# A change to a kernel

A Trainium2 kernel in raw Bass. Each change is traced through the code before it is run; then its result is given, and at the end why.

## The inputs

From the reference program:

~~~python
kernel_name = 'mk_macaron_d1_jaxref_r8_d86179'
_drawn_inputs = setup_inputs
def setup_inputs(seed: int=0):
    np.random.seed(seed)
    _w = jnp.asarray
    def _L0_attn_setup():
        import jax, jax.numpy as jnp
        import numpy as np
        import math
        D_MODEL, D_C, D_R, NH = (128, 128, 32, 16)
        HD = D_MODEL // NH
        B, T = (2, 256)
        def _rope_tables(T, d_R):
            inv_freq = 1.0 / 10000.0 ** (jnp.arange(0, d_R, 2, dtype=jnp.float32) / d_R)
            t = jnp.arange(T, dtype=jnp.float32)
            freqs = jnp.outer(t, inv_freq)
            return (jnp.cos(freqs), jnp.sin(freqs))
        def _rotary_apply(x, cos, sin):
            d = x.shape[-1]
            x1, x2 = (x[..., :d // 2], x[..., d // 2:])
            return jnp.concatenate([x1 * cos - x2 * sin, x2 * cos + x1 * sin], axis=-1)
        key = jax.random.key(seed)
        ks = jax.random.split(key, 8)
        s = lambda fan_in: 1.0 / math.sqrt(fan_in)
        return {'x': jax.random.normal(ks[0], (B, T, D_MODEL), jnp.float32), 'W_kv_down': jax.random.normal(ks[1], (D_MODEL, D_C), jnp.float32) * s(D_MODEL), 'W_k_up': jax.random.normal(ks[2], (D_C, D_MODEL), jnp.float32) * s(D_C), 'W_v_up': jax.random.normal(ks[3], (D_C, D_MODEL), jnp.float32) * s(D_C), 'W_q': jax.random.normal(ks[4], (D_MODEL, D_MODEL), jnp.float32) * s(D_MODEL), 'W_q_rope': jax.random.normal(ks[5], (D_MODEL, D_R), jnp.float32) * s(D_MODEL), 'W_k_rope': jax.random.normal(ks[6], (D_C, D_R), jnp.float32) * s(D_C), 'W_o': jax.random.normal(ks[7], (D_MODEL, D_MODEL), jnp.float32) * s(D_MODEL)}
    _L0_attn_in = _L0_attn_setup()
    def _L0_ffn_setup():
        import jax, jax.numpy as jnp
        import numpy as np
        TOP_K = 8
        NUM_EXPERTS = 32
        CAPACITY = 128
        key = jax.random.key(seed)
        k1, k2, k3, k4 = jax.random.split(key, 4)
        B, S, H, E, F = (2, 128, 128, NUM_EXPERTS, 96)
        return {'hidden_states': jax.random.normal(k1, (B, S, H), dtype=jnp.float32), 'gate_weight': jax.random.normal(k2, (E, H), dtype=jnp.float32) * 0.02, 'gate_up_proj': jax.random.normal(k3, (E, 2 * F, H), dtype=jnp.float32) * 0.02, 'down_proj': jax.random.normal(k4, (E, H, F), dtype=jnp.float32) * 0.02}
    _L0_ffn_in = _L0_ffn_setup()
    _d = {'L0_attn_x': _L0_attn_in['x'], 'L0_attn_W_kv_down': _L0_attn_in['W_kv_down'], 'L0_attn_W_k_up': _L0_attn_in['W_k_up'], 'L0_attn_W_v_up': _L0_attn_in['W_v_up'], 'L0_attn_W_q': _L0_attn_in['W_q'], 'L0_attn_W_q_rope': _L0_attn_in['W_q_rope'], 'L0_attn_W_k_rope': _L0_attn_in['W_k_rope'], 'L0_attn_W_o': _L0_attn_in['W_o'], 'L0_ffn_gate_weight': _L0_ffn_in['gate_weight'], 'L0_ffn_gate_up_proj': _L0_ffn_in['gate_up_proj'], 'L0_ffn_down_proj': _L0_ffn_in['down_proj']}
    _x0 = _d['L0_attn_x']
    _d['L0_attn_x'] = jax.random.normal(jax.random.fold_in(jax.random.key(seed), 1), (2, 1024, 128), dtype=_x0.dtype)
    del _x0
    return _d
def setup_inputs(seed=0):
    import zlib
    import numpy as np
    out = dict(_drawn_inputs(seed))
    spreads = {}
    factors = {'L0_ffn_gate_weight': 8.0, 'L0_ffn_gate_up_proj': 8.0, 'L0_ffn_down_proj': 8.0}
    for name, (base, spread) in spreads.items():
        noise = np.random.default_rng([zlib.crc32(name.encode()), seed]).standard_normal(out[name].shape)
        drawn = base * np.exp(spread * noise) if base else spread * noise
        out[name] = jnp.asarray(drawn.astype(out[name].dtype))
    for name, factor in factors.items():
        out[name] = (out[name] * factor).astype(out[name].dtype)
    return out
~~~

## The kernel

This version passes the check below. Parts that the changes do not touch are left out, as marked.

~~~python
from contextlib import ExitStack
import numpy as np
import concourse.bass as bass
from concourse import mybir
F32 = mybir.dt.float32
F32R = mybir.dt.float32r
BF16 = mybir.dt.bfloat16
ALU = mybir.AluOpType
ACT = mybir.ActivationFunctionType
AX = mybir.AxisListType
P = 128
B, T, D = 2, 1024, 128
N = B * T
NT = N // P
TB = T // P
NH, HD, DR = 16, 8, 32
E, F, TOPK, CAP = 32, 96, 8, 128
CE = 4
NCH = E // CE
BANK = 512
NPAIR = NH // 2
# ... lines 22 to 27 left out
UNROUTED = 4096.0
MASKED = -1e30
LOWEST = -3e38
TAKEN = -1e38
NG = 4
TG = NT // NG
LEAST = CAP * E // TOPK // P + 1
NEAR = (LEAST + 1) * P
RING = 2
# ... lines 37 to 39 left out
STEPS = [(0, 0), (0, 1), (1, 0), (0, 2), (1, 1), (0, 3), (1, 2), (1, 3), (1, 7), (1, 6), (1, 5), (1, 4)]
# ... lines 41 to 43 left out
NS = len(STEPS)
# ... lines 45 to 49 left out
        nq = BANK // w if BANK % w == 0 else 1
        UNITS += [(jt, o, w, q, nq) for q in range(0, 4, nq)]
EARLYU = sum(1 for u in UNITS if u[0] < BANK // P)
NU = len(UNITS)
# ... lines 54 to 59 stand in the diff
    return m if m < TURNED else m + 1
def unit_at(s):
    return s if s < TURNED else s - 1
SHARE = [4, 3, 4, 3, 4, 3, 4, 4, 3, 3, 3, 0]
LASTU = max(n for n in range(NS) if SHARE[n])
LATE = OPENS[1]
TH = BANK // P
# ... lines 67 to 73 stand in the diff
NOPES = [(0, 0), (1, 0), (0, 2), (1, 2), (0, 1), (1, 1), (0, 3), (1, 3)]
ASM = [(side, c, h) for side in range(2) for h in range(2) for c in range(N // BANK)]
ASMBANK = ((2, 3, 4, 5), (0, 6, 7, 2), (3, 4, 5, 1), (0, 6, 7, 2))
NB = 6
# ... lines 78 to 80 left out
def build(nc, x_in, w_kv_down, w_k_up, w_v_up, w_q, w_q_rope, w_k_rope, w_o,
# ... lines 82 to 87 left out
    def flat(a):
        return a.rearrange("p a b -> p (a b)")
# ... lines 90 to 93 left out
    with ctx:
        guT_d = nc.dram_tensor("guT_d", [NCH, P, CE * 2 * F], F32).ap()
        dnT_d = nc.dram_tensor("dnT_d", [NCH, F, CE * D], F32).ap()
        kn_d = nc.dram_tensor("kn_d", [2, NH * HD, N], F32).ap()
        qn_d = nc.dram_tensor("qn_d", [2, NH * HD, N], F32).ap()
        x = sb("x", [P, NT, D])
        xn = sb("xn", [P, NT, D])
        xnT = sb("xnT", [D, N])
        sq = sb("sq", [P, 4, P])
        ident = sq[:, 0, :]
# ... lines 104 to 109 left out
        gate_n = sb("gate_n", [E, D])
        gateT = sb("gateT", [D, E])
# ... lines 112 to 119 left out
        wat = sb("wat", [P, 5, D])
# ... lines 121 to 130 left out
        dns = [sb(f"dns{p}", [F, CE, D]) for p in range(RING)]
# ... lines 132 to 134 left out
        xp = sb("xp", [P, NT, 3, D], BF16, moe)
        rem = [sb(f"rem{g}", [P, TG, D], F32, moe) for g in range(NG)]
        lg = sb("lg", [P, NT, E], F32, moe)
# ... lines 138 to 142 left out
        rep = sb("rep", [P, NT, E], F32, moe)
        maskb = sb("maskb", [P, NT, E], BF16, moe)
# ... lines 145 to 195 left out
        attn = xn
        ps = ctx.enter_context(nc.psum_tensor("ps", [P, 8, BANK], F32))
# ... lines 198 to 205 left out
        stat_done, moments, var_ready, sd_ready, rstd_ready, xn_ready = (
            sem(n) for n in ("stat_done", "moments", "var_ready", "sd_ready", "rstd_ready", "xn_ready"))
        turned, xnT_ready, logits_done = sem("turned"), sem("xnT_ready"), sem("logits_done")
        part0, rem1, part1, split_done = sem("part0"), sem("rem1"), sem("part1"), sem("split_done")
        lg_copied, soft, exp_done, weigh_step, pr_ready, info_step, info_ready, top8, replaced, routed, unrouted = (
            sem(n) for n in ("lg_copied", "soft", "exp_done", "weigh_step", "pr_ready", "info_step", "info_ready", "top8", "replaced",
# ... lines 212 to 220 left out
        placed, combined, y_closed, yT_ready, y_turned, added = (
            sem(n) for n in ("placed", "combined", "y_closed", "yT_ready", "y_turned", "added"))
# ... lines 223 to 238 left out
        scores_done, probs_ready, pv_done, oS_ready, o_turned, oden_ready, attn_ready, wo_done, out_s = (
            sem(n) for n in ("scores_done", "probs_ready", "pv_done", "oS_ready", "o_turned", "oden_ready", "attn_ready",
# ... lines 241 to 247 left out
        def _(e):
# ... lines 249 to 256 left out
            def store_weights(c):
                e.wait_ge(w_copied, 2 * c + 4)
                e.dma_start(guT_d[c], flat3(gus[c][:, :, :, :])).then_inc(w_stored, 16)
                e.dma_start(dnT_d[c], flat(dns[c][:, :, :])).then_inc(w_stored, 16)
# ... lines 261 to 265 left out
            for n, w in enumerate((w_kv_down, w_k_up, w_v_up, w_q, w_o)):
                e.dma_start(wat[:, n, :], w).then_inc(watt_in, 16)
# ... lines 268 to 274 left out
            e.wait_ge(added, NG + RING)
# ... lines 276 to 279 left out
            def store_nope(u):
# ... lines 281 to 284 left out
                for r, src in enumerate(parts):
                    e.dma_start(dst[r, :, piece(c)], raw(src[:, :])).then_inc(nope_stored[u], 16)
# ... lines 287 to 290 left out
            def stage_pair(pair, p, part):
                for h in range(2):
                    rows = bass.ds((pair * 2 + h) * HD, HD)
                    cols = slice(part * B * BANK, (part + 1) * B * BANK)
# ... lines 295 to 299 left out
            def pair_step(pair, p, half):
                stage_shift(pair + 1, 1 - p, 0)
                e.wait_ge(scores_done, pair * 2 * NS + 2 * EARLY + 2)
                stage_pair(pair + RING, p, 0)
                stage_shift(pair + 1, 1 - p, 1)
                e.wait_ge(scores_done, (pair + 1) * 2 * NS)
# ... lines 306 to 314 left out
            ring_loop(e, pair_step, 0, NPAIR - RING - 1)
            for j in range(HALFQ):
                stage_shift(NPAIR - 1, 1, j)
            e.wait_ge(added, 2 * NG + RING)
            for c in range(RING, NCH):
                e.dma_start(flat3(gus[c][:, :, :, :]), guT_d[c]).then_inc(w_back[c - RING], 16)
                e.dma_start(flat(dns[c][:, :, :]), dnT_d[c]).then_inc(w_back[c - RING], 16)
            for i, g in enumerate(YORDER):
                b, r = g * TG // TB, g * TG % TB
                e.wait_ge(added, 2 * NG + i + 1 + RING)
# ... lines 325 to 327 left out
        def _(e):
# ... lines 329 to 335 left out
            e.sem_inc(attn_ready, 2)
# ... lines 337 to 346 left out
            e.wait_ge(consts_in, 32)
            e.tensor_copy(beforeb[:, :], sq[:, 1, :]).then_inc(bf_consts, 1)
            def split(k):
                for q in range(2):
# ... lines 351 to 357 stand in the diff
                    e.tensor_tensor(xp[:, t, 2, :], rem[g][:, :, :], xp[:, t, 1, :], ALU.subtract).then_inc(split_done, 1)
            e.wait_ge(iota_in, 16)
            e.tensor_copy(iotab[:, :], iota_s[:, 0:P]).then_inc(bf_consts, 1)
            split(0)
            e.tensor_copy(identb[:, :], sq[:, 0, :]).then_inc(bf_consts, 1)
            e.tensor_copy(maskQ, sq[:, 3, :]).then_inc(bf_consts, 1)
            e.tensor_scalar(minus[:, :], ident, -1.0, None, ALU.mult).then_inc(table_const, 1)
# ... lines 365 to 375 left out
            e.wait_ge(xn_ready, 2 * NT)
# ... lines 377 to 384 left out
            def stage_values(pair, p):
                e.wait_ge(pv_done, NS * (pair + 1))
                e.tensor_copy(Vst[p][:, :, :, 0:HD], V[:, :, bass.ds(pair * 2, 2), :]).then_inc(vst_ready, 1)
            def causal(pair, p):
                for n in DIAG:
                    j, kt = STEPS[n]
                    lo = kt * P - j * BANK
                    for b in range(B):
                        e.wait_ge(probs_ready, pair * 2 * NS + 2 * n + b + 1 + RING)
                        block = probs[n % RING][:, 2 * b:2 * b + 2, lo:lo + P]
                        e.affine_select(block, block, [[0, 2], [1, P]], ALU.is_ge, zero, base=0, channel_multiplier=-1).then_inc(masked, 1)
                    if n == DIAG[2] and pair + 1 < NPAIR:
                        stage_values(pair + 1, 1 - p)
            for k, (side, c, h) in enumerate(ASM):
                if h == 0:
# ... lines 400 to 405 left out
                    for to in range(2):
                        e.tensor_copy(st[1][to][0:ROPE3, piece(c)], st[0][0][0:ROPE3, piece(c)]).then_inc(rope_copied, 1)
# ... lines 408 to 410 left out
            for pair in range(NPAIR):
                causal(pair, pair % RING)
            e.wait_ge(vst_ready, NPAIR)
            e.wait_ge(wo_done, 1)
            split(1)
        @blk.scalar
        def _(e):
# ... lines 418 to 421 left out
            e.sem_inc(xnT_ready, RING)
# ... lines 423 to 426 left out
            def root(m, i):
                g = ORDER[m][i]
                t = slice(g * TG, (g + 1) * TG)
# ... lines 430 to 438 stand in the diff
                    if after and g >= 1:
# ... lines 440 to 452 stand in the diff
            def info_high(k):
                e.wait_ge(pr_ready, k + 1)
                e.activation(info[:, 2, :, :], pr[:, :, :], ACT.Copy).then_inc(info_step, 1)
            def info_mid(k):
                e.wait_ge(info_step, 3 * k + 2)
                e.activation(info[:, 3, :, :], wr[:, :, :], ACT.Copy).then_inc(info_step, 1)
            def experts(k):
                def gather_out(c, p):
                    e.wait_ge(gathered, k * NCH + c + 1)
                    e.wait_ge(gu_done, k * NCH + c + 1)
                    e.activation(flat(bufT[p][:, :, :]), ps[:, 0, :], ACT.Copy).then_inc(bufT_ready, 1)
                def step(c, p, h=0, first=False, last=False):
                    e.wait_ge(gu_done, k * NCH + c + 1 + RING)
                    e.wait_ge(silu_step, 2 * (k * NCH + c) + 1)
                    e.activation(flat(th[:, :, :]), ps[0:F, 1, :], ACT.Tanh, scale=0.5).then_inc(th_ready, 1)
                    if first and k == 0:
                        copy_weights(6)
                    if not last:
# ... lines 471 to 474 left out
                    for q in range(CE):
                        ins = e.activation(eoh[p][:, q, :], ps[:, 1, q * D:(q + 1) * D], ACT.Copy, scale=wslot[p][:, q:q + 1])
# ... lines 477 to 484 left out
                step(NCH - 1, 1, last=True)
                for i, j in enumerate(YORDER):
# ... lines 487 to 490 left out
                    e.activation(yT[:, j * BANK:(j + 1) * BANK], ps[:, 4 + j, :], ACT.Copy).then_inc(yT_ready, 1)
            def copy_weights(c):
                e.wait_ge(gu_turned, c + 1)
                e.activation(gus[c][:, :, :, :].rearrange("p (g e) s f -> p g (e s f)", g=2), ps[:, 4:6, 0:CE * F], ACT.Copy).then_inc(w_copied, 1)
                e.wait_ge(w_turned, c + 1)
                e.activation(flat(dns[c][:, :, :]), ps[0:F, 6, :], ACT.Copy).then_inc(w_copied, 1)
            root(0, 0)
            e.wait_ge(gate_turned, 1)
            e.activation(gateT[:, :], ps[:, 2, 0:E], ACT.Copy).then_inc(gate_copied, 1)
            root(0, 1)
            turned_out(0, 0)
            root(0, 2)
            first_part(0, 0)
            turned_out(0, 1)
            root(0, 3)
            copy_logits(0, 0)
            table_for(ACT.Exp)
            first_part(0, 1)
            copy_weights(0)
            turned_out(0, 2)
# ... lines 511 to 525 left out
            for c in range(NC):
                rows = slice(c * DR, (c + 1) * DR)
                e.activation(stacked[rows, :], sq[rows, 0, rows], ACT.Copy).then_inc(units_stacked, 1)
            for g in range(NG):
                root(1, g)
            e.wait_ge(w_stored, 32 * (NCH - RING))
            def compressed(i):
                c = YORDER[i]
                e.wait_ge(ckv_done, i + 1)
                e.activation(ckvT[:, c * BANK:(c + 1) * BANK], ps[:, 2 + i % RING, :], ACT.Copy).then_inc(ckvT_ready, 1)
            transposed(1, after=compressed)
            def low_high(side):
                e.wait_ge(low_done, side + 1)
                e.activation(lh[side][:, :], ps[:, side, :], ACT.Copy).then_inc(lowh_ready, 1)
            def rope_high(side):
                e.wait_ge(rsum_ready, side + 1)
                e.activation(rh[side][:, :], ra[side][:, :], ACT.Copy).then_inc(hi_ready, 1)
            def assembled(k):
                side, c, h = ASM[k]
                e.wait_ge(asm_done, k + 1)
                e.activation((Qst, Kst)[side][0][h][0:ROWS, piece(c)], ps[0:ROWS, ASMBANK[k // NC][c], :], ACT.Copy).then_inc(asm_act, 1)
            def nope_high(u):
# ... lines 548 to 550 left out
                e.activation(nh[u % NB][:, :], ps[:, u % NC, :], ACT.Copy).then_inc(nh_ready, 1)
            def nope_low(u):
                e.wait_ge(rest_done, u + 1)
                e.activation(nl[u % NB][:, :], ps[:, u % NC, :], ACT.Copy).then_inc(nl_ready, 1)
# ... lines 555 to 567 left out
            for g in range(NG):
                e.wait_ge(v_done, g + 1)
                e.activation(V[:, TG * g:TG * (g + 1), :, :].rearrange("p a b c -> p (a b c)"), ps[:, g, :], ACT.Copy).then_inc(v_ready, 1)
            def copy_values(pair, j):
                e.wait_ge(pv_done, (pair + 2) * NS + CLOSES[j] + 1)
                e.wait_ge(o_turned, pair * 2 + j + 1)
                e.activation(oS[j][:, :], ps[:, 4 + j, :], ACT.Copy).then_inc(oS_ready, 1)
            def pair_step(pair, p, half, first=False):
                for n, (j, kt) in enumerate(STEPS):
                    lo = max(0, kt * P - j * BANK)
                    for b in range(B):
                        e.wait_ge(scores_done, pair * 2 * NS + 2 * n + b + 1)
                        if b == 0:
                            e.wait_ge(pv_done, (pair + 2) * NS + n + 1 - RING)
                        e.activation(probs[n % RING][:, 2 * b:2 * b + 2, lo:BANK], ps[:, 2 * b:2 * b + 2, lo:BANK],
                                     ACT.Exp, scale=SCALE).then_inc(probs_ready, 1)
                    if n == 0 and not first:
                        copy_values(pair - 1, 1)
                    if n == CLOSES[0] + 2:
                        copy_values(pair, 0)
# ... lines 588 to 608 stand in the diff
            first_part(1, 3)
            copy_logits(1, 3)
            exps(1)
            info_high(1)
# ... lines 613 to 615 left out
        def _(e):
            e.sem_inc(added, RING)
            def tiles(g):
                return range(g * TG, (g + 1) * TG)
            def group(g):
                return slice(g * TG, (g + 1) * TG)
# ... lines 622 to 628 stand in the diff
                e.tensor_tensor(x[:, group(g), :], x[:, group(g), :], ps[:, bank, :].rearrange("p (t d) -> p t d", d=D), ALU.add).then_inc(added, 1)
            def stat(m, i):
                if m == 0:
                    e.wait_ge(x_in_s[i], 16)
                else:
                    e.wait_ge(added, NG * (m - 1) + i + 1 + RING)
                for t in tiles(ORDER[m][i]):
                    e.bn_stats(stats[:, t, :], x[:, t, :]).then_inc(stat_done, 1)
            def moment(m, i):
                e.wait_ge(stat_done, NT * m + TG * (i + 1))
                for t in tiles(ORDER[m][i]):
                    e.bn_aggr(mv[:, t, :], stats[:, t, :]).then_inc(moments, 1)
            def variance(m, i):
                t = group(ORDER[m][i])
                e.wait_ge(moments, NT * m + TG * (i + 1))
                e.tensor_scalar(var[:, t], mv[:, t, 1], EPS, None, ALU.add).then_inc(var_ready, 1)
            def norm(m, i):
                g = ORDER[m][i]
                e.wait_ge(sd_ready, m * NG + i + 1)
                e.reciprocal(rstd[:, group(g)], sd[:, group(g)]).then_inc(rstd_ready, 1)
                e.wait_ge(rstd_ready, m * NG + i + 1)
                if m >= 1:
                    e.wait_ge(split_done, NG)
# ... lines 652 to 677 stand in the diff
            def active(k):
                a0 = 3 * k
                e.tensor_reduce(least[:, TG:NT], pos_of(k, 1, NG)[0:1], AX.X, ALU.min).then_inc(act_step, 1)
                e.wait_ge(act_step, a0 + 1)
                e.tensor_scalar(least[:, TG:NT], least[:, TG:NT], float(CAP), None, ALU.is_lt).then_inc(act_step, 1)
                e.wait_ge(act_step, a0 + 2)
                e.tensor_reduce(nactf[:, :], least[:, TG:NT], AX.X, ALU.add).then_inc(act_step, 1)
                e.wait_ge(act_step, a0 + 3)
                e.tensor_scalar(nact[:, :], nactf[:, :], float(TG), float(LEAST), ALU.add, ALU.max).then_inc(nact_ready, 1)
            def below_best(k):
                e.wait_ge(top8, (k + 1) * NT)
                e.tensor_tensor(ze[:, :, 0:E], lg[:, :, :], t8[:, :, 0:1].broadcast_to([P, NT, E]), ALU.subtract).then_inc(soft, 1)
                e.tensor_tensor(ze[:, :, E:E + TOPK], t8[:, :, :], t8[:, :, 0:1].broadcast_to([P, NT, TOPK]), ALU.subtract).then_inc(soft, 1)
            def weights(k):
                e.wait_ge(exp_done, k + 1)
                e.tensor_reduce(den[:, :], ze[:, :, E:E + TOPK], AX.X, ALU.add).then_inc(weigh_step, 1)
# ... lines 694 to 696 left out
                e.scalar_tensor_tensor(out=pr[:, :, :], in0=ze[:, :, 0:E], scalar=0.25, in1=wide_of(rden[:, :]), op0=ALU.mult, op1=ALU.mult).then_inc(pr_ready, 1)
            def weight_rest(k):
                e.wait_ge(info_step, 3 * k + 1)
                e.tensor_tensor(wr[:, :, :], pr[:, :, :], info[:, 2, :, :], ALU.subtract).then_inc(info_step, 1)
            def weight_last(k):
                e.wait_ge(info_step, 3 * k + 3)
                e.wait_ge(info_const, 2 * (k + 1))
                e.tensor_tensor(info[:, 4, :, :], wr[:, :, :], info[:, 3, :, :], ALU.subtract).then_inc(info_ready, 1)
# ... lines 705 to 710 left out
            def still_hots(c, p, first=0, last=STILL):
                for t in range(first, last):
                    hot(c, p, t).then_inc(still_ready, 1)
            def more_hots(c, p, n):
# ... lines 715 to 733 stand in the diff
                    e.wait_ge(bf_consts, 2)
                masked_positions(k, 0, 1)
                e.wait_ge(posm_ready, 2 * k + 1)
                still_hots(0, 0)
# ... lines 738 to 741 left out
            def experts(k):
                e.wait_ge(nact_ready, k + 1)
                n = e.value_load(nact[0:1, 0:1], min_val=LEAST, max_val=NT)
                def slots(c, p):
# ... lines 746 to 750 left out
                    e.scalar_tensor_tensor(out=tok[p][:, :], in0=idx[:, :, 1], scalar=float(P), in1=idx[:, :, 0],
                                           op0=ALU.mult, op1=ALU.add).then_inc(slot_step, 1)
                    e.tensor_tensor(wtmp[:, :], idx[:, :, 2], idx[:, :, 3], ALU.add).then_inc(slot_step, 1)
                    e.wait_ge(slot_step, 2 * u + 2)
                    e.tensor_tensor(wslot[p][:, :], wtmp[:, :], idx[:, :, 4], ALU.add).then_inc(slots_ready, 1)
# ... lines 756 to 766 left out
                def step(c, p):
                    u = k * NCH + c
                    last = c == NCH - 1
                    if last:
# ... lines 771 to 773 left out
                    e.scalar_tensor_tensor(out=flat(ga[:, :, :]), in0=flat(th[:, :, :]), scalar=1.0, in1=ps[0:F, 1, :],
                                           op0=ALU.add, op1=ALU.mult).then_inc(silu_step, 1)
                    e.wait_ge(silu_step, 2 * u + 2)
                    e.tensor_tensor(flat(hT[:, :, :]), flat(ga[:, :, :]), ps[0:F, 2, :], ALU.mult).then_inc(silu_step, 1)
                    if last:
# ... lines 779 to 784 left out
                    if not last:
                        slots(c + 1, 1 - p)
                    e.wait_ge(eoh_ready, u + 1)
                    for q in range(CE):
                        ins = e.scalar_tensor_tensor(out=eol[p][:, q, :], in0=ps[:, 1, q * D:(q + 1) * D], scalar=wslot[p][:, q:q + 1],
                                                     in1=eoh[p][:, q, :], op0=ALU.mult, op1=ALU.subtract)
# ... lines 791 to 804 left out
            def front(m):
                stat(m, 0)
                stat(m, 1)
                moment(m, 0)
                variance(m, 0)
                stat(m, 2)
                moment(m, 1)
                variance(m, 1)
                norm(m, 0)
                stat(m, 3)
                moment(m, 2)
                variance(m, 2)
                norm(m, 1)
                moment(m, 3)
                variance(m, 3)
                norm(m, 2)
# ... lines 821 to 835 left out
            def rotate(side):
                e.wait_ge(rope_done, side + 1)
                e.tensor_tensor(ra[side][:, :], ps[:, 4 + 2 * side, :], cs[:, 0, :], ALU.mult).then_inc(ra_ready, 1)
                if side:
                    e.wait_ge(rsum_ready, side)
                e.tensor_tensor(rb[:, :], ps[:, 5 + 2 * side, :], cs[:, 1, :], ALU.mult).then_inc(rb_ready, 1)
                e.wait_ge(ra_ready, side + 1)
                e.wait_ge(rb_ready, side + 1)
                e.tensor_tensor(ra[side][:, :], ra[side][:, :], rb[:, :], ALU.add).then_inc(rsum_ready, 1)
            def rope_low(side):
                e.wait_ge(hi_ready, side + 1)
                e.tensor_tensor(rl[side][:, :], ra[side][:, :], rh[side][:, :], ALU.subtract).then_inc(lo_ready, 1)
            def low_rest(side):
                e.wait_ge(lowh_ready, side + 1)
                e.tensor_tensor(ll[side][:, :], ps[:, side, :], lh[side][:, :], ALU.subtract).then_inc(lowl_ready, 1)
# ... lines 851 to 862 left out
            def maxima(pair, first, last, banks=RING):
                for m in range(first, last):
# ... lines 865 to 868 left out
                    to = mxh[0 if jt < TH else 1 + o // BANK][:, q:q + nq, jt % TH]
                    e.wait_ge(mscores_done, pair * NU + m + 1)
                    if nq == 1 and o + w == (jt + 1) * P:
                        if pair * NU + m >= RING:
                            e.wait_ge(mx_ready, pair * NU + m + 1)
                        e.tensor_tensor_reduce(summed[m % RING][:, 0:w], s, maskf[:, BANK - w:BANK], 1.0, LOWEST,
                                               ALU.add, ALU.max, to).then_inc(mx_ready, 1)
                    else:
                        e.tensor_reduce(to, s.rearrange("p (q k) -> p q k", k=w), AX.X, ALU.max).then_inc(mx_ready, 1)
            def shift(pair, j):
# ... lines 879 to 881 left out
                e.tensor_scalar(shf[j][:, :], ps[0:4 * TH, 7 - j, 0:P], -1.0, None, ALU.mult).then_inc(shf_ready, 1)
# ... lines 883 to 885 left out
            def normalise(pair, j):
# ... lines 887 to 889 left out
                e.wait_ge(attn_ready, u + 2)
                e.reciprocal(ord_[:, :, :], o[:, :, :, HD]).then_inc(oden_ready, 1)
                e.wait_ge(oden_ready, u + 1)
                for b in range(B):
                    dst = attn[:, b * TB + 4 * j:b * TB + 4 * j + 4, pair * 2 * HD:(pair + 1) * 2 * HD].rearrange("p t (h c) -> p t h c", h=2)
                    ins = e.tensor_tensor(dst, o[:, :, 2 * b:2 * b + 2, 0:HD],
                                          ord_[:, :, 2 * b:2 * b + 2].unsqueeze(3).broadcast_to([P, 4, 2, HD]), ALU.mult)
                ins.then_inc(attn_ready, 1)
            def attend(pair, first=False, last=False):
                if not last:
                    maxima(pair + 1, 0, BEFORE[1])
                if not first:
# ... lines 902 to 907 stand in the diff
                    normalise(pair, 0)
                    maxima(pair + 1, turned_at, NU)
                    join(pair + 1)
                    shift(pair + 1, 1)
            e.wait_ge(mask_const, 2)
            maxima(0, 0, NU, banks=4)
            join(0)
            shift(0, 1)
# ... lines 916 to 924 stand in the diff
                add(2, g)
        @blk.tensor
        def _(e):
# ... lines 928 to 932 left out
            e.sem_inc(pv_done, 2 * NS)
            e.sem_inc(oS_ready, 2)
            e.sem_inc(o_turned, 2)
            def idle_work(bank, times):
# ... lines 937 to 949 stand in the diff
                    turn(n, g, src)
                    if after and g >= 1:
# ... lines 952 to 964 stand in the diff
                idle_work(4, idle)
                e.wait_ge(nat_in[c % WRING], 32 * (c // WRING + 1))
                for q in range(2 * CE):
                    ins = e.transpose(ps[:, 4 + q // CE, (q % CE) * F:(q % CE + 1) * F], wgn[c % WRING][:, q, :], ident[0:F, 0:F])
                ins.then_inc(gu_turned, 1)
                e.wait_ge(w_copied, 2 * c + 2)
# ... lines 971 to 978 stand in the diff
                    e.matmul(ps[:, own, 0:TG * E], beforeb[:, :], flat(maskb[:, 0:TG, :]), start=True, stop=False, skip_group_check=True)
                    for t in range(TG - 1):
                        ins = e.matmul(ps[:, own, (t + 1) * E:TG * E].rearrange("p (t e) -> p t e", e=E), onesb[:, :],
                                       maskb[:, t:t + 1, :].broadcast_to([P, TG - 1 - t, E]), start=False, stop=t == TG - 2, skip_group_check=True)
                    ins.then_inc(pos_done, 1)
                    e.matmul(ps[:, rest, TG * E:], zerosb[:, 0:P], zerosb[:, TG * E:], start=True, stop=False, skip_group_check=True)
                else:
                    e.matmul(ps[:, rest, g * TG * E:(g + 1) * TG * E], beforeb[:, :], flat(maskb[:, g * TG:(g + 1) * TG, :]), start=False, stop=False, skip_group_check=True)
                for t in range(g * TG, (g + 1) * TG):
                    to = max(t + 1, TG)
                    if to < NT:
                        ins = e.matmul(ps[:, rest, to * E:].rearrange("p (t e) -> p t e", e=E), onesb[:, :],
                                       maskb[:, t:t + 1, :].broadcast_to([P, NT - to, E]), start=False, stop=t == NT - 2, skip_group_check=True)
                if g == NG - 1:
                    ins.then_inc(pos_done, 1)
            def experts(k):
# ... lines 995 to 997 left out
                def index(c, p, t, first=False, last=False):
                    for q in range(CE):
                        ins = e.matmul(ps[:, 3, q * 8:q * 8 + 5], onehot[p][:, bass.ds(t, 1), q, :].rearrange("p o c -> p (o c)"),
                                       info[:, :, bass.ds(t, 1), c * CE + q].rearrange("p w a -> p (w a)"),
                                       start=first and q == 0, stop=last, skip_group_check=True)
                    if last:
                        ins.then_inc(indexed, 1)
                def gather_tile(c, p, t, with_index, first=False, last=False):
                    for part in range(3):
                        ins = e.matmul(ps[:, 0, :], xp[:, bass.ds(t, 1), part, :].rearrange("p o d -> p (o d)"),
                                       onehot[p][:, bass.ds(t, 1), :, :].rearrange("p o e c -> p (o e c)"),
                                       start=first and part == 0, stop=last and part == 2, skip_group_check=True)
                    if last:
                        ins.then_inc(gathered, 1)
                    if with_index:
                        index(c, p, t, first, last)
# ... lines 1014 to 1021 left out
                def gather_more(c, p, with_index=True):
# ... lines 1023 to 1026 left out
                    gather_tile(c, p, n - 1, with_index, last=True)
                def find(c, p):
# ... lines 1029 to 1034 left out
                    index(c, p, n - 1, last=True)
                def turn_sums(i):
                    e.wait_ge(yT_ready, k * NC + i + 1)
                    e.wait_ge(added, 2 * k * NG + i + 1)
# ... lines 1039 to 1128 left out
            e.transpose(ps[:, 2, 0:E], gate_n[:, :], ident[0:E, 0:E]).then_inc(gate_turned, 1)
# ... lines 1130 to 1152 left out
            def compress(i):
                c = YORDER[i]
                e.wait_ge(xnT_ready, NG + i + 1 + RING)
                if i >= RING:
                    e.wait_ge(ckvT_ready, i - 1)
                e.matmul(ps[:, 2 + i % RING, :], wat[:, 0, :], xnT[:, c * BANK:(c + 1) * BANK], start=True, stop=True).then_inc(ckv_done, 1)
            transposes(1, xn, compress)
            def rope(side):
                src = (xnT, ckvT)[side]
# ... lines 1162 to 1166 left out
            def low(side):
                src = (xnT, ckvT)[side]
# ... lines 1169 to 1197 left out
            def nope(u):
                side, c = NOPES[u]
                src, w = ((xnT, 3), (ckvT, 1))[side]
                if u >= NC:
                    e.wait_ge(nl_ready, u - NC + 1)
                e.matmul(ps[:, u % NC, :], wat[:, w, :], src[:, c * BANK:(c + 1) * BANK], start=True, stop=True, skip_group_check=True).then_inc(nope_done, 1)
# ... lines 1204 to 1219 left out
            e.wait_ge(xnT_ready, 2 * NG + RING)
# ... lines 1221 to 1225 left out
            for r in range(len(ASM) // NC):
                if r == 1:
                    idle_work(0, 5)
                assemble(r)
            def maxima(pair, p, half, first, last, banks=RING):
                for m in range(first, last):
# ... lines 1232 to 1240 left out
                    bank = 7 - place_of(m) % banks
# ... lines 1242 to 1250 left out
                    if covered:
                        e.matmul(ps[:, bank, :].rearrange("p (q k) -> p q k", k=w), identb[:, :],
                                 maskQw[:, 2 * P - w:2 * P].unsqueeze(1).broadcast_to([P, nq, w]), start=True, stop=False, skip_group_check=True)
                    for i in range(nq):
                        h, b = (q0 + i) // B, (q0 + i) % B
                        ins = e.matmul(ps[:, bank, i * w:(i + 1) * w], Qst[p][h][0:ROWS, column(b, jt * P):column(b, jt * P) + P],
# ... lines 1257 to 1261 left out
            def turn_maxima(pair, j):
# ... lines 1263 to 1266 left out
                e.transpose(ps[0:4 * TH, 7 - j, 0:P], (mxh[0], mx)[j][:, :, :].rearrange("p q t -> p (q t)"), ident).then_inc(mx_turned, 1)
# ... lines 1268 to 1272 left out
            e.wait_ge(ones_in, 16 * 2 * RING)
            def turn_out(pair, j):
                u = pair * 2 + j
                e.wait_ge(oS_ready, u + 1 + 2)
# ... lines 1277 to 1282 stand in the diff
                for b in range(B):
                    e.wait_ge(probs_ready, pair * 2 * NS + 2 * n + b + 1)
                    for h in range(2):
                        ins = e.matmul(ps[:, 2 * b + h, lo:BANK], Kst[p][h][0:ROWS + 1, column(b, kt * P):column(b, kt * P) + P],
# ... lines 1287 to 1292 left out
            def pair_step(pair, p, half, first=False, last=False):
                e.wait_ge(vst_ready, pair + 1)
                def unit(n, k, of):
                    if not last:
                        maxima(pair + 1, 1 - p, half + p, BEFORE[n] + SHARE[n] * k // of, BEFORE[n] + SHARE[n] * (k + 1) // of)
                def weighted(n):
                    j, kt = STEPS[n]
                    lo = max(0, kt * P - j * BANK)
                    e.wait_ge(probs_ready, pair * 2 * NS + 2 * n + 2 + RING)
                    if n in DIAG:
                        e.wait_ge(masked, pair * B * len(DIAG) + B * (DIAG.index(n) + 1))
                    if n == OPENS[j]:
                        e.wait_ge(attn_ready, pair * 2 + j + 1)
# ... lines 1306 to 1313 left out
                for n in range(NS):
                    if n == 1 and not first:
                        turn_out(pair - 1, 1)
                    if n == 0 and not last:
# ... lines 1318 to 1324 left out
                    if n + 1 < NS:
                        scores(pair, p, n + 1, unit)
                    elif not last:
                        e.wait_ge(shift_in[0][1 - p], 32 * (half + p + 1))
# ... lines 1329 to 1334 stand in the diff
            for pair in range(NPAIR):
# ... lines 1336 to 1355 stand in the diff
            positions(1, 0)
            idle_work(0, 2)
            positions(1, 1)
            idle_work(0, 2)
            positions(1, 2)
            idle_work(0, 2)
            positions(1, 3)
# ... lines 1363 to 1367 left out
    before = (a[:, None] < a[None, :]).astype(np.float32)
# ... lines 1369 to 1380 left out
def kernel(**inputs):
# ... lines 1382 to 1389 left out
    args.append(nc.dram_tensor("out_0", (B, T, D), F32, kind="ExternalOutput").ap())
# ... lines 1391 to 1393 left out
~~~

## The check

Each version is built for the chip and then run in the instruction-level simulator with its race detector on. The run must end, and the outputs must be finite and agree with the reference within bounds. A version can fail by a data race, a semaphore race, a deadlock, NaN or inf, wrong values, a read of memory that it has not written, or a refusal by the build. The simulator fills memory that was never written with NaN and refuses most reads of bytes that still belong to an earlier tile.

## Change 1, to the kernel above

~~~diff
--- before.py
+++ after.py
@@ -54,6 +54,8 @@
 TURNED = EARLYU + 1
 def column(b, t):
     return (t // BANK * B + b) * BANK + t % BANK
+def turn_bank(n, i):
+    return WBANK[i] if n == 2 and i < RING else i % RING
 def piece(c):
     return slice(column(c // HALFQ, c % HALFQ * BANK), column(c // HALFQ, c % HALFQ * BANK) + BANK)
 def place_of(m):
@@ -67,7 +69,10 @@
 BEFORE = [sum(SHARE[:n]) for n in range(NS + 1)]
 NC = N // BANK
 YORDER = (2, 3, 1, 0)
-ORDER = ((0, 1, 2, 3), YORDER, (0, 1, 2, 3))
+HORDER = (0, 2, 1, 3)
+ORDER = ((0, 1, 2, 3), YORDER, HORDER)
+TORDER = ((0, 1, 2, 3), YORDER, HORDER, HORDER)
+WBANK = (6, 7, 2, 3)
 LBANK = ((2, 7), (6, 7))
 PBANK = ((2, 3), (6, 5))
 VALUES = [4 * NC + 2 + 4 * g for g in range(NG)]
@@ -351,7 +356,8 @@
                     e.tensor_copy(info[:, q, :, :], tokinfo_s[:, :, q:q + 1].broadcast_to([P, NT, E])).then_inc(info_const, 1)
                 for g in range(NG):
                     u = k * NG + g
-                    t = slice(g * TG, (g + 1) * TG)
+                    to = ORDER[2 * k][g]
+                    t = slice(to * TG, (to + 1) * TG)
                     e.wait_ge(rem1, u + 1)
                     e.tensor_copy(xp[:, t, 1, :], rem[g][:, :, :]).then_inc(part1, 1)
                     e.wait_ge(part1, u + 1)
@@ -430,9 +436,9 @@
                 e.wait_ge(var_ready, m * NG + i + 1)
                 e.activation(sd[:, t], var[:, t], ACT.Sqrt).then_inc(sd_ready, 1)
             def turned_out(n, i):
-                g = YORDER[i] if n == 1 else i
+                g = TORDER[n][i]
                 e.wait_ge(turned, n * NG + i + 1)
-                e.activation(xnT[:, g * BANK:(g + 1) * BANK], ps[:, i % RING, :], ACT.Copy).then_inc(xnT_ready, 1)
+                e.activation(xnT[:, g * BANK:(g + 1) * BANK], ps[:, turn_bank(n, i), :], ACT.Copy).then_inc(xnT_ready, 1)
             def transposed(n, after=None):
                 for g in range(NG):
                     turned_out(n, g)
@@ -440,13 +446,15 @@
                         after(g - 1)
                 if after:
                     after(NG - 1)
-            def first_part(k, g):
+            def first_part(k, i):
+                g = ORDER[2 * k][i]
                 t = slice(g * TG, (g + 1) * TG)
-                e.wait_ge(xn_ready, 2 * k * NT + (g + 1) * TG)
+                e.wait_ge(xn_ready, 2 * k * NT + (i + 1) * TG)
                 e.activation(xp[:, t, 0, :], xn[:, t, :], ACT.Copy).then_inc(part0, 1)
-            def copy_logits(k, g):
-                e.wait_ge(logits_done, k * NG + g + 1)
-                e.activation(flat(lg[:, g * TG:(g + 1) * TG, :]), ps[:, LBANK[k][g % RING], g * TG * E:(g + 1) * TG * E], ACT.Copy).then_inc(lg_copied, 1)
+            def copy_logits(k, i):
+                g = ORDER[2 * k][i]
+                e.wait_ge(logits_done, k * NG + i + 1)
+                e.activation(flat(lg[:, g * TG:(g + 1) * TG, :]), ps[:, LBANK[k][i % RING], g * TG * E:(g + 1) * TG * E], ACT.Copy).then_inc(lg_copied, 1)
             def exps(k):
                 e.wait_ge(soft, 2 * (k + 1))
                 e.activation(ze[:, :, :], ze[:, :, :], ACT.Exp).then_inc(exp_done, 1)
@@ -588,21 +596,22 @@
             pair_step(0, 0, 0, first=True)
             ring_loop(e, pair_step, 1, NPAIR - 2)
             pair_step(NPAIR - 1, 1, 0)
-            copy_values(NPAIR - 1, 1)
             table_for(ACT.Sqrt)
-            transposed(2)
             root(2, 0)
             root(2, 1)
+            copy_values(NPAIR - 1, 1)
+            turned_out(2, 2)
+            turned_out(2, 3)
             turned_out(3, 0)
-            root(2, 2)
             first_part(1, 0)
-            root(2, 3)
             turned_out(3, 1)
             copy_logits(1, 0)
+            first_part(1, 1)
+            root(2, 2)
+            copy_logits(1, 1)
+            root(2, 3)
             table_for(ACT.Exp)
-            first_part(1, 1)
             turned_out(3, 2)
-            copy_logits(1, 1)
             first_part(1, 2)
             turned_out(3, 3)
             copy_logits(1, 2)
@@ -622,7 +631,7 @@
             def add(n, i):
                 if n == 1:
                     e.wait_ge(wo_done, i + 1)
-                    g, bank = i, 2 + i % RING
+                    g, bank = HORDER[i], WBANK[i]
                 else:
                     e.wait_ge(y_turned, (n // 2) * NG + i + 1)
                     g, bank = YORDER[i], i % RING
@@ -652,26 +661,29 @@
                 for t in tiles(g):
                     e.tensor_scalar(xn[:, t, :], x[:, t, :], mv[:, t, 0:1], rstd[:, t:t + 1],
                                     ALU.subtract, ALU.mult).then_inc(xn_ready, 1)
-            def rest_of(k, g):
-                e.wait_ge(part0, k * NG + g + 1)
-                e.tensor_tensor(rem[g][:, :, :], xn[:, group(g), :], xp[:, group(g), 0, :], ALU.subtract).then_inc(rem1, 1)
+            def rest_of(k, i):
+                g = group(ORDER[2 * k][i])
+                e.wait_ge(part0, k * NG + i + 1)
+                e.tensor_tensor(rem[i][:, :, :], xn[:, g, :], xp[:, g, 0, :], ALU.subtract).then_inc(rem1, 1)
             def wide_of(a, n=E):
                 return a.unsqueeze(2).broadcast_to([P, NT, n])
-            def best(k, g):
-                e.wait_ge(lg_copied, k * NG + g + 1)
+            def best(k, i):
+                g = ORDER[2 * k][i]
+                e.wait_ge(lg_copied, k * NG + i + 1)
                 for t in tiles(g):
                     e.max(t8[:, t, :], lg[:, t, :]).then_inc(top8, 1)
-                e.wait_ge(top8, k * NT + (g + 1) * TG)
+                e.wait_ge(top8, k * NT + (i + 1) * TG)
                 for t in tiles(g):
                     e.match_replace(rep[:, t, :], t8[:, t, :], lg[:, t, :], LOWEST).then_inc(replaced, 1)
-            def choice(k, g):
-                e.wait_ge(replaced, k * NT + (g + 1) * TG)
-                e.tensor_scalar(maskb[:, group(g), :], rep[:, group(g), :], TAKEN, None, ALU.is_lt).then_inc(routed, 1)
-                e.tensor_scalar(rep[:, group(g), :], rep[:, group(g), :], TAKEN, UNROUTED, ALU.is_ge, ALU.mult).then_inc(unrouted, 1)
+            def choice(k, i):
+                g = group(ORDER[2 * k][i])
+                e.wait_ge(replaced, k * NT + (i + 1) * TG)
+                e.tensor_scalar(maskb[:, g, :], rep[:, g, :], TAKEN, None, ALU.is_lt).then_inc(routed, 1)
+                e.tensor_scalar(rep[:, g, :], rep[:, g, :], TAKEN, UNROUTED, ALU.is_ge, ALU.mult).then_inc(unrouted, 1)
             def pos_of(k, first, last):
                 return ps[:, PBANK[k][first > 0], first * TG * E:last * TG * E].rearrange("p (t e) -> p t e", e=E)
             def masked_positions(k, first, last):
-                e.wait_ge(unrouted, k * NG + last)
+                e.wait_ge(unrouted, k * NG + (1 if last == 1 else NG))
                 e.wait_ge(pos_done, 2 * k + 1 + (first > 0))
                 t = slice(first * TG, last * TG)
                 e.tensor_tensor(posm[:, t, :], pos_of(k, first, last), rep[:, t, :], ALU.add).then_inc(posm_ready, 1)
@@ -715,19 +727,59 @@
                 with e.Fori(STILL, n - 1) as t:
                     hot(c, p, t)
                 hot(c, p, n - 1).then_inc(hot_ready, 1)
+            def choose_first():
+                rest_of(0, 0)
+                best(0, 0)
+                norm(0, 3)
+                choice(0, 0)
+                best(0, 1)
+                rest_of(0, 1)
+                choice(0, 1)
+                best(0, 2)
+                rest_of(0, 2)
+                choice(0, 2)
+                best(0, 3)
+                choice(0, 3)
+            def half_early():
+                for i in range(RING):
+                    e.wait_ge(turned, 2 * NG + i + 1)
+                    e.tensor_copy(xnT[:, HORDER[i] * BANK:(HORDER[i] + 1) * BANK], ps[:, turn_bank(2, i), :]).then_inc(xnT_ready, 1)
+                for i in range(RING):
+                    add(1, i)
+                for i in range(RING):
+                    stat(2, i)
+                for i in range(RING):
+                    moment(2, i)
+                    variance(2, i)
+                norm(2, 0)
+            def choose_second():
+                norm(2, 1)
+                rest_of(1, 0)
+                add(1, 2)
+                add(1, 3)
+                stat(2, 2)
+                best(1, 0)
+                choice(1, 0)
+                moment(2, 2)
+                variance(2, 2)
+                stat(2, 3)
+                best(1, 1)
+                choice(1, 1)
+                moment(2, 3)
+                variance(2, 3)
+                norm(2, 2)
+                rest_of(1, 1)
+                norm(2, 3)
+                best(1, 2)
+                rest_of(1, 2)
+                choice(1, 2)
+                best(1, 3)
+                choice(1, 3)
             def route(k):
-                rest_of(k, 0)
-                best(k, 0)
-                norm(2 * k, 3)
-                choice(k, 0)
-                best(k, 1)
-                rest_of(k, 1)
-                choice(k, 1)
-                best(k, 2)
-                rest_of(k, 2)
-                choice(k, 2)
-                best(k, 3)
-                choice(k, 3)
+                if k == 0:
+                    choose_first()
+                else:
+                    choose_second()
                 below_best(k)
                 rest_of(k, 3)
                 if k == 0:
@@ -902,6 +954,7 @@
                     normalise(pair - 1, 1)
                 if last:
                     normalise(pair, 0)
+                    half_early()
                 else:
                     turned_at = BEFORE[CLOSES[0] + 3]
                     maxima(pair + 1, BEFORE[1], turned_at)
@@ -916,9 +969,6 @@
             for pair in range(NPAIR):
                 attend(pair, first=pair == 0, last=pair == NPAIR - 1)
             normalise(NPAIR - 1, 1)
-            for g in range(NG):
-                add(1, g)
-            front(2)
             route(1)
             experts(1)
             for g in range(NG):
@@ -937,13 +987,13 @@
                 for _ in range(times):
                     e.matmul(ps[:, bank, :], zerosb[:, 0:P], zerosb[:, :], start=True, stop=True, skip_group_check=True)
             def turn(n, i, src, idle=0):
-                g = YORDER[i] if n == 1 else i
+                g = TORDER[n][i]
                 e.wait_ge(xnT_ready, n * NG + i + 1)
-                idle_work(i % RING, idle)
+                idle_work(turn_bank(n, i), idle)
                 if n != 2:
                     e.wait_ge(xn_ready, (n - n // 3) * NT + (i + 1) * TG)
                 for q in range(TG):
-                    ins = e.transpose(ps[:, i % RING, q * P:(q + 1) * P], src[:, g * TG + q, :], ident)
+                    ins = e.transpose(ps[:, turn_bank(n, i), q * P:(q + 1) * P], src[:, g * TG + q, :], ident)
                 ins.then_inc(turned, 1)
             def transposes(n, src, after=None):
                 for g in range(NG):
@@ -952,13 +1002,14 @@
                         after(g - 1)
                 if after:
                     after(NG - 1)
-            def logits(k, g, idle=1):
-                if g >= RING:
-                    e.wait_ge(lg_copied, k * NG + g - RING + 1)
-                idle_work(LBANK[k][g % RING], idle)
-                e.wait_ge(xnT_ready, 3 * k * NG + g + 1 + RING)
+            def logits(k, i, idle=1):
+                g = ORDER[2 * k][i]
+                if i >= RING:
+                    e.wait_ge(lg_copied, k * NG + i - RING + 1)
+                idle_work(LBANK[k][i % RING], idle)
+                e.wait_ge(xnT_ready, 3 * k * NG + i + 1 + RING)
                 for t in range(g * TG, (g + 1) * TG):
-                    ins = e.matmul(ps[:, LBANK[k][g % RING], t * E:(t + 1) * E], xnT[:, t * P:(t + 1) * P], gateT[:, :], start=True, stop=True)
+                    ins = e.matmul(ps[:, LBANK[k][i % RING], t * E:(t + 1) * E], xnT[:, t * P:(t + 1) * P], gateT[:, :], start=True, stop=True)
                 ins.then_inc(logits_done, 1)
             def turn_weights(c, idle=1):
                 e.wait_ge(w_copied, 2 * c + 1)
@@ -971,8 +1022,9 @@
                 for q in range(CE):
                     ins = e.transpose(ps[0:F, 6, q * D:(q + 1) * D], wdn[c % WRING][:, q, :], ident)
                 ins.then_inc(w_turned, 1)
-            def positions(k, g):
-                e.wait_ge(routed, k * NG + g + 1)
+            def positions(k, i):
+                g = ORDER[2 * k][i]
+                e.wait_ge(routed, k * NG + i + 1)
                 own, rest = PBANK[k]
                 if g == 0:
                     e.wait_ge(lg_copied, k * NG + 3)
@@ -1277,6 +1329,12 @@
                 for q in range(4):
                     ins = e.transpose(ps[:, 4 + j, q * P:(q + 1) * P], oS[j][:, q * P:(q + 1) * P], ident)
                 ins.then_inc(o_turned, 1)
+            def project_out(i):
+                g = HORDER[i]
+                e.wait_ge(xnT_ready, 2 * NG + i + 1 + RING)
+                for t in range(g * TG, (g + 1) * TG):
+                    ins = e.matmul(ps[:, WBANK[i], (t - g * TG) * D:(t - g * TG + 1) * D], xnT[:, t * P:(t + 1) * P], wat[:, 4, :], start=True, stop=True)
+                ins.then_inc(wo_done, 1)
             def scores(pair, p, n, unit=None):
                 j, kt = STEPS[n]
                 lo = max(0, kt * P - j * BANK)
@@ -1329,6 +1387,13 @@
                         scores(pair + 1, 1 - p, 0)
                     if n == LASTU + 1 and not last:
                         turn_maxima(pair + 1, 1)
+                    if last and n == NS - 3:
+                        e.wait_ge(attn_ready, 2 * NPAIR + 1)
+                        for i in range(RING):
+                            turn(2, i, attn)
+                    if last and n == NS - 2:
+                        for i in range(RING):
+                            project_out(i)
                     weighted(n)
             e.wait_ge(shift_in[0][0], 32)
             scores(0, 0, 0)
@@ -1336,20 +1401,16 @@
                 pair_step(pair, pair % RING, pair // RING, first=pair == 0, last=pair == NPAIR - 1)
             turn_out(NPAIR - 1, 1)
             e.wait_ge(attn_ready, 2 * NPAIR + 2)
-            transposes(2, attn)
-            for g in range(NG):
-                e.wait_ge(xnT_ready, 2 * NG + g + 1 + RING)
-                e.wait_ge(added, NG + g + 1)
-                for q in range(TG):
-                    t = g * TG + q
-                    ins = e.matmul(ps[:, 2 + g % RING, q * D:(q + 1) * D], xnT[:, t * P:(t + 1) * P], wat[:, 4, :], start=True, stop=True)
-                ins.then_inc(wo_done, 1)
-            turn(3, 0, xn, 20)
-            turn(3, 1, xn, 4)
-            logits(1, 0, 2)
+            for i in range(RING, NG):
+                turn(2, i, attn)
+            for i in range(RING, NG):
+                project_out(i)
+            turn(3, 0, xn, 2)
+            turn(3, 1, xn, 2)
+            logits(1, 0, 1)
+            logits(1, 1, 1)
             turn(3, 2, xn, 4)
-            logits(1, 1, 2)
-            turn(3, 3, xn, 4)
+            turn(3, 3, xn, 2)
             logits(1, 2, 2)
             logits(1, 3, 2)
             idle_work(0, 2)
~~~

### Trace

1. Hunks in order.
   - `turn_bank`, `HORDER`, `TORDER`, `WBANK`: new group order 0,2,1,3 and banks 6,7,2,3.
   - gpsimd `split`: `xp` slice by `ORDER[2*k][g]`.
   - scalar `turned_out`, `first_part`, `copy_logits`: order and banks.
   - scalar tail: `root(2,0)` and `root(2,1)` move ahead of `copy_values(NPAIR - 1, 1)`; two `turned_out(2,·)` go to vector.
   - vector `add`, `rest_of`, `best`, `choice`, `masked_positions`: order. New `half_early`, `choose_second`; `front(2)` goes.
   - tensor `turn`, `logits`, `positions`: order. New `project_out`, run partly inside the last pair; the wait on `added` goes.

2. Are groups 0 and 2 of `attn` final at n = 9 of pair 7? `normalise(pair, j)` writes tiles `b * TB + 4 * j` on: for j = 0, tiles 0–3 and 8–11, which are groups 0 and 2. `attn_ready` starts at 2 and rises once per normalise, so (7,0) makes it 17 = `2 * NPAIR + 1`, the value waited for. `CLOSES[0]` is 5, and scalar issues `copy_values(pair, 0)` at n = 7. The line of `turn_out(pair, 0)` is left out, so its place before n = 9 is not seen; vector expects it around n = 8.

3. `turn(2,0)` and `turn(2,1)` wait for `xnT_ready` 9 and 10; 2 + 4 + 4 = 10 holds. They write banks 6 and 7. Earlier users were maxima and shift, read by vector before `normalise(7,0)`, and the last pair issues no maxima. `turned` becomes 9 and 10, which `half_early` awaits. Its copies read PSUM and write fp32 SBUF, legal on vector.

4. Do two engines race on `xnT_ready`? Vector makes it 11 and 12. Scalar's `turned_out(2,2)` needs `turned` 11, and `turn(2,2)` comes after `project_out(1)`, which waits for 12. So 13 and 14 follow strictly.

5. `project_out(0)` waits for 11, after the copy out of bank 6; `project_out(1)` for 12. `add(1,0)` waits `wo_done` 1, reads bank 6 and makes `added` 7; `stat(2,0)` waits 4 + 0 + 1 + 2 = 7. The removed `added` wait guarded reuse of banks 2 and 3; four projections now have four banks. Banks 0–3 held scores, and `weighted(11)` has waited for the last exp before `turn(2,2)` uses bank 0.

6. Is there a cycle at the end of the pair? Vector's `norm(2,0)` waits for `sd_ready` 9 from `root(2,0)`, which scalar reaches after exp 11. Exp 11 needs `scores(11)`, issued at n = 10 ahead of `project_out`, and `pv_done` of step 9, ahead of it too. `root(2,1)` needs `variance(2,1)`, issued before `norm(2,0)`. Only then come `copy_values(7,1)`, `turn_out`, `normalise(7,1)`. No cycle shows.

7. `attn` is `xn`: does `norm(2,0)` destroy unread data? It writes group 0, already transposed. `norm(2,1)` writes group 2, also transposed. `norm(2,2)` writes group 1 after `add(1,2)`, hence after `turn(2,2)`.

8. Second half. `turn(3,0)` waits 13 and bank 0 is drained; `xn_ready` 2·NT+4 comes from `norm(2,0)`. `logits(1,0)` waits 15, `logits(1,1)` 16. `best(1,1)` needs `copy_logits(1,1)`, which follows `root(2,2)`, whose `variance(2,2)` vector issues before `best(1,1)`. `norm(2,3)` needs `root(2,3)` after `copy_logits(1,1)`, already available. `turn(3,2)` waits 15 and 2·NT+12, supplied by `norm(2,2)`. These orders terminate.

9. Positions: groups come 0,2,1,3. The start matmuls remain in group 0, and the last is group 3, whose t = 14 product raises `pos_done`. Addition over tiles does not depend on the middle order. Bank 6 is free at `lg_copied` 7. `masked_positions` waits for 1 or for all four, which fits group 0 first. `rem[i]` is written and read by index while `xp` uses the mapped group on scalar, vector and gpsimd alike.

10. `wo_done` has another reader, untouched: gpsimd runs `e.wait_ge(vst_ready, NPAIR)`, `e.wait_ge(wo_done, 1)`, `split(1)`. Its first instruction is `e.tensor_copy(info[:, q, :, :], tokinfo_s...)`, with no wait inside. Before the change, `wo_done` 1 came after all `weighted` steps, `turn_out(7,1)` and `attn_ready` 18: the whole attention had ended. Now it comes from `project_out(0)` at n = 10, issued before `weighted(10)` and `weighted(11)`.

11. Does something else hold gpsimd back? `causal(7)` ends with DIAG step n = 11, the pair (1,4), so gpsimd has seen exp 11. Scores have therefore finished with `Qst` and `Kst`. `weighted(11)` however waits for that same `masked` increment, so it runs while gpsimd proceeds to `info`. It reads `probs[1]` and `Vst[1]`; then `oS` and `ord_` are written.

12. Does `info` share bytes with these? Its declaration is left out. Neighbours such as `xp`, `rem`, `lg`, `rep`, `maskb` live in the `moe` scope. `split(1)` rewrites the constant planes 0 and 1 for the second layer, needless unless attention reuses that memory. The gpsimd wait on its own `vst_ready` at NPAIR, the staging of `Vst[1]`, suggests an overlap with `Vst`. Against that, an overlap solely with `Qst` or `Kst` would be harmless, and the addresses are not printed.

13. Do the other `moe` writes slip early? Scalar's `first_part(1,0)` follows `turned_out(2,3)`, and vector's `rest_of(1,0)` follows `part0`. Sync's reload waits for `added` 10. These still come after attention; only `info` lost its barrier.

14. Weighing: counts, banks and orders close, and no certain deadlock or wrong value shows. The open fault is the early `wo_done` 1, which lets gpsimd write `info` over attention memory while `weighted(11)` or the output copy uses it. It depends on an unseen layout, but the rewrite of the constants and the two waits make an overlap likely. The forecast is a data race, with a pass as the nearest alternative.

Verdict before the run: it fails with a data race (chance of passing: 42 in 100).

### Result

The version passed the check. It also gave the right result on a Trainium2 chip.

## Why change 1 passed

A near version deadlocked:

~~~text
DeadlockException: Deadlock detected!
simulate(): machine quiescent with 70 timeline(s) still parked — deadlock:
  core 0 I-1502: parked on SemWait { wait: SyncWait { sync_type: semaphore, id: 137, ant_name: Some("logits_done"), wait_mode: sem_ge_imm, wait_value: Some(6), wait_reg: None }, receive_overhead_ns: 8 }
  core 0 I-364: parked on SemWait { wait: SyncWait { sync_type: semaphore, id: 181, ant_name: Some("added"), wait_mode: sem_ge_imm, wait_value: Some(11), wait_reg: None }, receive_overhead_ns: 0 }
[cut]
~~~

From that version to this one:

~~~diff
--- before.py
+++ after.py
@@ -1408,8 +1408,8 @@
             turn(3, 0, xn, 2)
             turn(3, 1, xn, 2)
-            logits(1, 0, 2)
+            logits(1, 0, 1)
+            logits(1, 1, 1)
             turn(3, 2, xn, 4)
-            logits(1, 1, 2)
-            turn(3, 3, xn, 4)
+            turn(3, 3, xn, 2)
             logits(1, 2, 2)
             logits(1, 3, 2)
~~~

The easiest place to break is the loop between tensor, scalar and vector around group index 1 of the second layer. In `choose_second`, vector issues `best(1, 1)` before `norm(2, 2)`. `best(1, 1)` waits for `lg_copied` 6, from `copy_logits(1, 1)`, which waits for `logits_done` 6. `turn(3, 2, xn, 4)` needs `xn_ready` 2·16 + 12 = 44, which only `norm(2, 2)` completes.

The line that keeps it right is `logits(1, 1, 1)`, placed before `turn(3, 2, xn, 4)`. It waits for `xnT_ready` 16, which is `turned_out(3, 1)`, and that needs none of vector's norms later than `norm(2, 1)`.

The near version put `turn(3, 2, xn, 4)` first. Tensor then waited for `norm(2, 2)`, vector for the copied logits, and scalar for `logits(1, 1, 2)`, which stood behind tensor's wait. The message's `logits_done` 6 is 4 + 1 + 1, matching scalar's wait in `copy_logits(1, 1)`. The `added` 11 wait is likely the output loop's first, 8 + 0 + 1 + 2, a consequence. The rule comes from the code: each engine's stream meets its waits in order. The message shows the cycle's effect.

The chip run separately gave the right result.

The trace in hindsight. Step 14 went wrong, with step 12 before it: "the rewrite of the constants and the two waits make an overlap likely". Steps 10 and 11 are sound: `wo_done` 1 now comes from `project_out(0)`, ahead of `weighted(10)`, and nothing printed orders the `info` write after `weighted(11)`. Between the `info` write and the other engines' SBUF accesses here, an ordering gap is a race only with shared bytes. The printed lines show no address shared by `info` and what attention still uses, so the forecast needed a fact that step 12 admitted was absent. The clean run indicates that no such conflict occurred.

Step 8 reached the deciding place and ended "These orders terminate", citing `variance(2,2)` before `best(1,1)` and `norm(2,2)` for `turn(3,2)`. It never said that `logits(1, 1, 1)` must precede `turn(3, 2, xn, 4)` because `best(1, 1)` precedes `norm(2, 2)`. Both orders are printed, in the tensor tail and in `choose_second`. The other counts recheck.

To carry over. Forecast a data race from a weakened wait between two compute engines only where shared bytes, or in PSUM a shared bank and quadrant, are shown. Forecast a race from a weakened wait only where shared bytes are shown.
